# A change to a kernel

A Trainium2 kernel in raw Bass for eight cores. Each change is traced through the code before it is run; then its result is given, and at the end why.

## The inputs

From the reference program:

~~~python
kernel_name = 'mk_seq_preln_d1_jaxref_2048_b43df5'
~~~

The reference program's inputs, by name, type and shape, before any split over the cores:

~~~text
L0_attn_x: float32 [4, 4096, 2048]
L0_attn_Wq: float32 [2048, 2048]
L0_attn_bq: float32 [2048]
L0_attn_Wk: float32 [2048, 2048]
L0_attn_bk: float32 [2048]
L0_attn_Wv: float32 [2048, 2048]
L0_attn_bv: float32 [2048]
L0_attn_Wo: float32 [2048, 2048]
L0_attn_bo: float32 [2048]
L0_ffn_w_gate: float32 [8192, 2048]
L0_ffn_w_up: float32 [8192, 2048]
L0_ffn_w_down: float32 [2048, 8192]
~~~

## The kernel

This version passes the check below. Parts that the changes do not touch are left out, as marked.

~~~python
import numpy as np
from contextlib import ExitStack
import concourse.bass as bass
import concourse.mybir as mybir
from concourse.bass_utils import run_bass_kernel_spmd
F32 = mybir.dt.float32
BF16 = mybir.dt.bfloat16
FP8 = mybir.dt.float8e4
I32 = mybir.dt.int32
AF = mybir.ActivationFunctionType
ALU = mybir.AluOpType
AX = mybir.AxisListType
D = 2048
S = 4096
NH = 16
DH = 128
DF = 8192
OWN = 2048
NIC = D // 128
NW_OWN = OWN // 512
NW_KV = S // 512
NKB = S // 128
TWO_PI = 2.0 * np.pi
CH = float(np.round(TWO_PI * 2 ** 11) * 2.0 ** -11)
CM = float(np.round((TWO_PI - CH) * 2 ** 25) * 2.0 ** -25)
CL = float(np.round((TWO_PI - CH - CM) * 2 ** 39) * 2.0 ** -39)
CR = float(np.float32(TWO_PI - CH - CM - CL))
IH = float(np.float32(1.0 / TWO_PI))
IL = float(np.float32(1.0 / TWO_PI - IH))
PH = float(np.float32(np.pi / 2))
PM2 = float(np.float32(np.pi / 2 - PH))
PL2 = float(np.float32(np.pi / 2 - PH - PM2))
PIM = float(np.nextafter(np.float32(np.pi), np.float32(0.0)))
MAGIC = float(3 * 2 ** 51)
RND = float(3 * 2 ** 22)
SCALE = float(np.float32(1.0 / np.sqrt(128.0)))
class _RInst:
    __slots__ = ("incs",)
    def __init__(self):
        self.incs = []
    def then_inc(self, sem, val=1):
        self.incs.append((sem, val))
        return self
class Rec:
    FUSE = ("tensor_tensor", "tensor_scalar", "scalar_tensor_tensor", "tensor_copy",
            "tensor_reduce", "reciprocal", "memset", "activation")
    def __init__(self, name):
        self.name = name
        self.ops = []
        self.seen = {}
    def _op(self, meth, *a, **k):
        inst = _RInst()
        self.ops.append((meth, a, k, inst))
        return inst
    def __getattr__(self, meth):
        if meth.startswith("_") or meth in ("name", "ops", "seen", "replay"):
            raise AttributeError(meth)
        return lambda *a, **k: self._op(meth, *a, **k)
# ... lines 59 to 78 left out
    def __init__(self, h, name):
        self.h = h
        self.name = name
        self.v = 0
    def inc(self, inst, n=1):
        inst.then_inc(self.h, n)
        self.v += n
        return self.v
def build_program(upto=99):
    nc = bass.Bass("TRN2", target_bir_lowering=False)
    d_xkv = nc.dram_tensor("xkv", [S, D], F32, kind="ExternalInput")
    d_WqT = nc.dram_tensor("WqT", [D, D], F32, kind="ExternalInput")
    d_WkT = nc.dram_tensor("WkT", [D, D], F32, kind="ExternalInput")
    d_WvT = nc.dram_tensor("WvT", [D, D], F32, kind="ExternalInput")
    d_WoT = nc.dram_tensor("WoT", [D, D], F32, kind="ExternalInput")
    d_bqT = nc.dram_tensor("bqT", [128, NH], F32, kind="ExternalInput")
    d_bkT = nc.dram_tensor("bkT", [128, NH], F32, kind="ExternalInput")
    d_bqS = nc.dram_tensor("bqS", [128, NH], F32, kind="ExternalInput")
    d_bkS = nc.dram_tensor("bkS", [128, NH], F32, kind="ExternalInput")
    d_bvb = nc.dram_tensor("bvb", [128, D], F32, kind="ExternalInput")
    d_bob = nc.dram_tensor("bob", [128, D], F32, kind="ExternalInput")
    d_wgT = nc.dram_tensor("wgT", [D, DF], F32, kind="ExternalInput")
    d_wuT = nc.dram_tensor("wuT", [D, DF], F32, kind="ExternalInput")
    d_wdT = nc.dram_tensor("wdT", [DF, D], F32, kind="ExternalInput")
    d_qpos = nc.dram_tensor("qpos", [1, OWN], F32, kind="ExternalInput")
    d_pos = nc.dram_tensor("pos", [1, NKB + 128], F32, kind="ExternalInput")
    d_kpos = nc.dram_tensor("kpos", [128, NKB], F32, kind="ExternalInput")
    d_jcol = nc.dram_tensor("jcol", [128, 1], F32, kind="ExternalInput")
    d_sgn = nc.dram_tensor("sgn", [128, 1], F32, kind="ExternalInput")
    d_ident = nc.dram_tensor("ident", [128, 128], F32, kind="ExternalInput")
    d_out = nc.dram_tensor("out", [OWN, D], F32, kind="ExternalOutput")
    d_xlnkv = nc.dram_tensor("xlnkv", [S, D], BF16)
    d_qT = nc.dram_tensor("qTd", [D, OWN], BF16)
    d_kT = nc.dram_tensor("kTd", [D, S], BF16)
    d_v = nc.dram_tensor("vd", [NH, 128, NKB, 128], BF16)
    d_x1 = nc.dram_tensor("x1d", [OWN, D], F32)
    d_xint = nc.dram_tensor("xintd", [OWN, D], BF16)
    d_h = nc.dram_tensor("hd", [NW_OWN, DF // 512, 128, 2048], F32)
    d_w0 = nc.dram_tensor("w0d", [16, 128, 1024], FP8)
    d_wdt = nc.dram_tensor("wdtd", [4, 8, 128, 4096], FP8)
    Y = Rec("sync")
    T = Rec("tensor")
    V = Rec("vector")
    Sc = Rec("scalar")
    G = Rec("gpsimd")
    RECS = [Y, T, V, Sc, G]
    st = ExitStack()
    sems = []
    def mksem(name):
        s = Sem(st.enter_context(nc.semaphore(name)), name)
        sems.append(s)
        return s
    sT = mksem("sT")
    sV = mksem("sV")
    sS = mksem("sS")
    sG = mksem("sG")
    dm = {n: mksem("d_" + n) for n in
          ["misc", "x0", "x1", "xt0", "xt1", "w0", "st0", "st1", "q0", "q1",
           "kv0", "kv1", "c0", "c1", "h0", "h1", "o0", "o1", "p0", "p1",
           "g0", "g1", "u0", "u1", "dd0", "dd1", "wr0", "wr1", "wr2", "tn0",
           "tn1", "wa0", "wa1", "wb0", "wb1", "gx0", "gx1", "gs0", "gs1", "gi",
           "W0", "W1", "W2", "xl0", "xl1", "xl2", "ls0", "ls1", "bv", "bv1", "bv2", "kv2", "kv3", "tw", "ts", "wg0", "wg1", "wg2", "wg3", "l0", "l1", "l2", "hs0", "hs1", "hs2", "wd0", "wd1", "wd2", "wd3",
           "xi0", "xi1", "xi2", "xi3", "ob0", "ob1", "ob2", "ob3", "vs0", "vs1", "vs2", "vs3",
           "r0", "r1", "r2"] + [f"t{w}" for w in range(8)]}
    def wait(rec, *toks):
        for sem, val in toks:
            if val > rec.seen.get(sem.name, 0):
                rec.seen[sem.name] = val
                rec.wait_ge(sem.h, val)
    def barrier_all():
        for r in RECS:
            wait(r, *[(s, s.v) for s in sems])
    sb = lambda name, shape, dt: st.enter_context(nc.sbuf_tensor(name, shape, dt))
# ... lines 152 to 163 left out
    sbA = lambda name, shape, dt: pA.enter_context(nc.sbuf_tensor(name, shape, dt))
# ... lines 165 to 170 left out
    sb01 = lambda name, shape, dt: p01.enter_context(nc.sbuf_tensor(name, shape, dt))
    g_sel = sb01("g_sel", [128, 143], BF16)
# ... lines 173 to 183 left out
    big = [st.enter_context(nc.psum_tensor(f"big{i}", [128, 1024], F32)) for i in range(2)]
    pb = [big[i // 2][:, (i % 2) * 512:(i % 2 + 1) * 512] for i in range(4)]
    pb += [st.enter_context(nc.psum_tensor(f"pb{i}", [128, 512], F32))[:] for i in (4, 5)]
    prel = [(sT, 0)] * 8
    def vop(meth, *a, **k):
        wait(V, (sV, sV.v))
        return sV.inc(getattr(V, meth)(*a, **k))
    def sop(meth, *a, **k):
        wait(Sc, (sS, sS.v))
        return sS.inc(getattr(Sc, meth)(*a, **k))
    def gop(meth, *a, **k):
        wait(G, (sG, sG.v))
        return sG.inc(getattr(G, meth)(*a, **k))
    def top(meth, *a, **k):
        return sT.inc(getattr(T, meth)(*a, **k))
    gop("memset", g_ones_row[:], 1.0)
# ... lines 200 to 217 left out
    def kv_of(n):
        if n <= LAST3:
            b = (n % 3) * 6144
            return kvR[:, b:b + 3072], kvR[:, b + 3072:b + 6144], n % 3
        b = ((n - LAST3 - 1) % 2) * 8192
        return kvR[:, b:b + 4096], kvR[:, b + 4096:b + 8192], 3 + (n - LAST3 - 1) % 2
    def load_head(n):
# ... lines 225 to 236 left out
        W = 1024 * (t + 1)
# ... lines 238 to 243 left out
    with ExitStack() as p1:
        sb1 = lambda name, shape, dt: p1.enter_context(nc.sbuf_tensor(name, shape, dt))
        banks = pb + [p1.enter_context(nc.psum_tensor(f"p1b{i}", [128, 512], F32))[:]
# ... lines 247 to 252 left out
        vo = [sb1(f"p1_vo{i}", [128, 512], BF16)[:] for i in range(2)]
# ... lines 254 to 264 left out
        NEARLY = 28
        xslot = [b % 3 if b < NEARLY else b % 2 for b in range(NKB)]
        lslot = [b % 2 if b < NEARLY else 0 for b in range(NKB)]
        def x_load(b):
            xsem[xslot[b]].inc(Sc.dma_start(xb[xslot[b]], d_xkv.ap()[b * 128:(b + 1) * 128, :]),
                               16)
        def x_load_after(b):
            later = [c for c in range(b + 1, NKB) if xslot[c] == xslot[b]]
            if later:
                x_load(later[0])
# ... lines 275 to 282 left out
        def bv_load(g, *frees):
            wait(Y, *frees)
            bvsem[g].inc(Y.dma_start(bvbuf[g], d_bvb.ap()[:, g * 512:(g + 1) * 512]), 16)
            return (bvsem[g], bvsem[g].v)
# ... lines 287 to 290 left out
        KQ = [(k, g) for k in ("k", "q") for g in range(8)]
        WV = [W0f, W1f, W2f, W1f]
        WSRC = {"v": d_WvT, "k": d_WkT, "q": d_WqT}
# ... lines 294 to 299 left out
        def W_load(u, *frees):
            wait(G, *frees)
            cw = 512 if u[0] == "v" else 256
            for part in range(4):
                src = WSRC[u[0]].ap()[part * 512:(part + 1) * 512,
                                      u[1] * cw:(u[1] + 1) * cw].rearrange(
                    "(c p) o -> p c o", p=128)
                dst = wbuf[u][:, part * 4 * cw:(part + 1) * 4 * cw].rearrange(
                    "p (c o) -> p c o", c=4)
                wsm[u].inc(G.dma_start(dst, src), 16)
            wtok[u] = (wsm[u], wsm[u].v)
# ... lines 311 to 316 left out
        wait(T, (sV, sV.v), memtok)
        top("matmul", banks[7][:, 0:1], g_ones_row[:], g_c127[:], start=True, stop=True)
        wait(T, misctok)
        top("matmul", banks[6][:, 0:128], g_ones_row[:], qposr, start=True, stop=True)
        wait(V, (sT, sT.v), misctok)
        vop("tensor_copy", g_rec127[:], banks[7][:, 0:1])
# ... lines 323 to 331 left out
        def ln_stats(b):
            sl = xslot[b]
            st3 = lnS[:, (b % 3) * 32:(b % 3 + 1) * 32]
            wait(V, (xsem[sl], xsem[sl].v))
            for i in range(4):
                sV.inc(V.bn_stats(st3[:, i * 6:(i + 1) * 6], xb[sl][:, i * 512:(i + 1) * 512]))
            vop("bn_aggr", st3[:, 24:26], st3[:, 0:24])
            vop("tensor_scalar", st3[:, 26:27], st3[:, 25:26], 1e-5, None, ALU.add)
            wait(Sc, (sV, sV.v))
            sop("activation", st3[:, 27:28], st3[:, 26:27], AF.Ln)
            sop("activation", st3[:, 28:29], st3[:, 27:28], AF.Exp, bias=0.0, scale=-0.5)
            return (sS, sS.v)
        def ln_norm(b, rtok):
            sl = xslot[b]
            so = lslot[b]
            st3 = lnS[:, (b % 3) * 32:(b % 3 + 1) * 32]
            wait(V, rtok)
            vop("scalar_tensor_tensor", st3[:, 29:30], st3[:, 24:25], -1.0, st3[:, 28:29],
                ALU.mult, ALU.mult)
# ... lines 351 to 359 left out
        def turn(b):
            so = lslot[b]
            x3 = xT[b // 4][:].rearrange("p (c t) -> p c t", c=NIC)
            toks = []
            wait(T, lntok[b], identtok)
            for half in range(2):
# ... lines 366 to 373 left out
                if half == 0:
                    wait(Sc, (sT, sT.v), *x7free[b // 4])
                    sS.inc(Sc.activation(dst, src, AF.Identity))
                    toks.append((sS, sS.v))
                else:
                    wait(V, (sT, sT.v), *x7free[b // 4])
                    sV.inc(V.tensor_copy(dst, src))
                    toks.append((sV, sV.v))
                tfree[half] = toks[-1]
            lfree[so] = (sT, sT.v)
            xttok[b] = toks
        x7free = {w: [] for w in range(NW_KV)}
        vsem = [dm["vs0"], dm["vs1"], dm["vs2"], dm["vs3"]]
        vfree = [None] * 4
        nbank = [0]
        nvo = [0]
        vlast = {}
        def v_unit(b, g):
# ... lines 392 to 395 left out
            wait(T, wtok[("v", g)], *xttok[b], bankfree[bk])
            for ic in range(NIC):
                m = T.matmul(banks[bk], xT[w][:, ic * 512 + (b % 4) * 128:
                                              ic * 512 + (b % 4 + 1) * 128],
                             wb[:, ic * 512:(ic + 1) * 512],
                             start=(ic == 0), stop=(ic == NIC - 1))
            sT.inc(m)
            vlast[g] = (sT, sT.v)
            e = nvo[0] % (4 if g < 2 else 2)
            nvo[0] += 1
            wait(V, (sT, sT.v), bvtok[g])
            if vfree[e]:
                wait(V, vfree[e])
            sV.inc(V.tensor_tensor(vo[e], banks[bk], bvbuf[g], ALU.add))
            bankfree[bk] = (sV, sV.v)
            wait(Y, (sV, sV.v))
            vsem[e].inc(Y.dma_start(
                d_v.ap()[g * 4:(g + 1) * 4, :, b, :].rearrange("h p d -> p h d"),
                vo[e].rearrange("p (h d) -> p h d", h=4)), 16)
            vfree[e] = (vsem[e], vsem[e].v)
        for b in range(NKB + 2):
            if b < NKB:
# ... lines 418 to 438 left out
        for mi, (wd, Rr, Cc) in enumerate([(d_wgT, D, DF), (d_wuT, D, DF)]):
            for ti in range(Rr // 128):
                for c in range(Cc // 1024):
                    items.append((mi, wd.ap()[ti * 128:(ti + 1) * 128, c * 1024:(c + 1) * 1024]))
        wsem = [dm["wb0"], dm["wb1"]]
        wfree = [(sV, sV.v)] * 2
        wi = [0]
        wpend = []
        def wa_load():
            k = wi[0]
            if k >= len(items):
                return
            wi[0] += 1
            sl = k % 2
            wait(Y, wfree[sl])
            wsem[sl].inc(Y.dma_start(wat[sl], items[k][1]), 16)
            wpend.append((k, (wsem[sl], wsem[sl].v)))
        def wa_reduce():
            if not wpend:
# ... lines 458 to 477 left out
        def wa_step():
            wa_reduce()
# ... lines 480 to 489 left out
        NT = NKB + 128
        def tables():
# ... lines 492 to 500 left out
            wait(T, tok, bankfree[bk], postok)
            top("matmul", banks[bk][:, 0:1], g_ones_row[:], tsm[0:1, 1:2], start=True, stop=True)
            top("matmul", banks[bk][:, 128:128 + NT], g_ones_row[:], posr, start=True,
                stop=True)
            wait(Sc, (sT, sT.v))
# ... lines 506 to 553 left out
        def table_block(b, which):
            sinP, cosP = ttab[:, NKB:NT], ttab[:, NT + NKB:2 * NT]
            tab, c0 = (Ctab, 0) if which == 0 else (Stab, 64)
            out = tab[:, b * 128:(b + 1) * 128]
            vop("tensor_scalar", out, cosP, tbase[:, c0 + b:c0 + b + 1], None, ALU.mult)
            vop("scalar_tensor_tensor", out, sinP, tbase[:, c0 + 32 + b:c0 + 33 + b], out,
                ALU.mult, ALU.add)
        bvtok[2] = bv_load(2, vfree[2], vfree[3])
        tsteps, tdone, tabq = tables(), [], list(range(NKB))
        for g in (2, 3):
# ... lines 564 to 566 left out
            for b in range(NKB):
                v_unit(b, g)
                wa_step()
                if g == 2:
                    if not tdone and next(tsteps, 1):
                        tdone.append(1)
                    for _ in range(2 if tdone else 0):
                        if tabq:
                            table_block(tabq.pop(0), 0)
                else:
                    table_block(b, 1)
            while g == 2 and tabq:
                table_block(tabq.pop(0), 0)
        vend = (sV, sV.v)
        qs = [W1f[:, i * 512:(i + 1) * 512] for i in range(2)]
        t1 = [W1f[:, 1024 + i * 512:1536 + i * 512] for i in range(2)]
        t2 = W1f[:, 2048:2560]
        ro = [W1f[:, 2560 + i * 256:2816 + i * 256].bitcast(BF16) for i in range(3)]
        sq = [W1f[:, 3328 + i * 256:3584 + i * 256].bitcast(BF16) for i in range(3)]
        ones128 = bvt[:, 256:384]
        nmk, nmq = bvt[:, 0:128], bvt[:, 128:256]
        vop("memset", bvt[:, 0:256], 0.0)
        vop("memset", ones128, 1.0)
        identf = bvt[:, 384:512]
        wait(V, identtok)
        vop("tensor_copy", identf, g_ident[:])
        nmtok = (sV, sV.v)
        pN = banks[7]
        pNfree = [(sV, sV.v)]
        qsfree = [(sV, sV.v)] * 2
        rofree = [[(sV, sV.v)]] * 3
        sqfree = [(sV, sV.v)] * 3
        rsem = [dm["r0"], dm["r1"], dm["r2"]]
        ropeq = []
        sqq = []
        normq = []
        wait(Sc, vend)
        def rope_tail():
            i, kind, h, w, nw, qtok, bk = ropeq.pop(0)
            e, e3 = i % 2, i % 3
            bT, bs = (g_bkT, g_bkS) if kind == "k" else (g_bqT, g_bqS)
            c0 = w * 512 if kind == "k" else w * 1024
            wait(V, qtok)
            sV.inc(V.scalar_tensor_tensor(t1[e], banks[bk], bT[:, h:h + 1],
                                          Ctab[:, c0:c0 + 512], ALU.add, ALU.mult))
            bankfree[bk] = (sV, sV.v)
            vop("scalar_tensor_tensor", t2, qs[e], bs[:, h:h + 1], Stab[:, c0:c0 + 512],
                ALU.add, ALU.mult)
            qsfree[e] = (sV, sV.v)
            wait(V, *rofree[e3])
            vop("tensor_tensor", ro[e3], t1[e], t2, ALU.add)
            rtok = (sV, sV.v)
            wait(Y, rtok)
            dst = d_kT if kind == "k" else d_qT
            rsem[e3].inc(Y.dma_start(
                dst.ap()[h * 128:(h + 1) * 128, w * 512:(w + 1) * 512], ro[e3]), 16)
            sqq.append((i, kind, h, w, nw, rtok, (rsem[e3], rsem[e3].v)))
        def square():
            i, kind, h, w, nw, rtok, dtok = sqq.pop(0)
            e3 = i % 3
            wait(Sc, rtok, sqfree[e3])
            sS.inc(Sc.activation(sq[e3], ro[e3], AF.Square))
            rofree[e3] = [dtok, (sS, sS.v)]
            normq.append((i, kind, h, w, nw, (sS, sS.v)))
        def norm():
            i, kind, h, w, nw, stok = normq.pop(0)
            e3 = i % 3
            wait(T, stok)
            if w == 0:
                wait(T, pNfree[0])
            top("matmul", pN, g_sel[:, 15 - w:143 - w], sq[e3],
                start=(w == 0), stop=(w == nw - 1))
            sqfree[e3] = (sT, sT.v)
            if w == nw - 1:
                wait(V, (sT, sT.v))
                nm = nmk if kind == "k" else nmq
                vop("tensor_reduce", nm[0:16, h:h + 1], pN[0:16, :], AX.X, ALU.max)
                pNfree[0] = (sV, sV.v)
        i = 0
        wlast = {}
        wait(V, vlast[3])
        wait(Sc, vlast[3])
        for gi, u in enumerate(KQ):
            kind, g = u
            wb = wbuf[u]
            nw = NW_KV if kind == "k" else NW_OWN
            if gi + 1 < len(KQ):
                W_load(KQ[gi + 1], vend if gi == 0 else wlast[gi - 1])
            if gi == 10:
                stored = [(s, s.v) for s in rsem + vsem]
            if gi == 12:
                wait(Y, wlast[7], *stored)
                for n in range(3):
                    load_head(n)
            for hh in range(2):
                h = g * 2 + hh
                for w in range(nw):
                    xw = w if kind == "k" else 2 * w
                    bk = nbank[0] % 7
                    nbank[0] += 1
                    wait(T, wtok[u], bankfree[bk])
                    for ic in range(NIC):
                        m = T.matmul(banks[bk], wb[:, ic * 256 + hh * 128:
                                                   ic * 256 + (hh + 1) * 128],
                                     xT[xw][:, ic * 512:(ic + 1) * 512],
                                     start=(ic == 0), stop=(ic == NIC - 1))
                    sT.inc(m)
                    mtok = (sT, sT.v)
                    e = i % 2
                    wait(Sc, mtok, qsfree[e])
                    sS.inc(Sc.activation(qs[e][0:64, :], banks[bk][64:128, :], AF.Identity))
                    sS.inc(Sc.activation(qs[e][64:128, :], banks[bk][0:64, :], AF.Identity))
                    qtok = (sS, sS.v)
                    ropeq.append((i, kind, h, w, nw, qtok, bk))
                    if len(ropeq) > 1:
                        rope_tail()
                    if len(sqq) > 1:
                        square()
                    if len(normq) > 1:
                        norm()
                    wa_step()
                    i += 1
            wlast[gi] = (sT, sT.v)
        while ropeq:
            rope_tail()
        while sqq:
            square()
        while normq:
            norm()
        while wpend:
            wa_reduce()
        wait(T, (sV, sV.v), *[bankfree[b] for b in (3, 4)])
        for j, nm in enumerate((nmk, nmq)):
            sT.inc(T.transpose(banks[3 + j][:, 0:128], nm, identf))
            wait(V, (sT, sT.v))
            vop("tensor_reduce", g_nB[0:16, j:j + 1], banks[3 + j][0:16, 0:16], AX.X, ALU.max)
        wait(Sc, (sV, sV.v))
        sop("activation", g_nB[0:16, 0:2], g_nB[0:16, 0:2], AF.Ln)
        wait(V, (sS, sS.v))
        vop("tensor_tensor", g_nB[0:16, 2:3], g_nB[0:16, 0:1], g_nB[0:16, 1:2], ALU.add)
        wait(Sc, (sV, sV.v))
        sop("activation", g_nB[0:16, 3:4], g_nB[0:16, 2:3], AF.Exp, bias=0.0, scale=0.5)
        wait(V, (sS, sS.v))
        vop("tensor_scalar", g_Bd[0:16, :], g_ident[0:16, 0:16], g_nB[0:16, 3:4], -SCALE,
            ALU.mult, ALU.mult)
        wait(T, (sV, sV.v), bankfree[5])
        top("matmul", banks[5][:, 0:NH], ones128, g_Bd[:], start=True, stop=True)
        wait(V, (sT, sT.v))
        vop("tensor_copy", g_negB[:], banks[5][:, 0:NH])
# ... lines 716 to 719 left out
    NTB = OWN // 128
    with ExitStack() as p2:
        p2l = ExitStack()
        p2r = ExitStack()
        sb2 = lambda name, shape, dt: p2l.enter_context(nc.sbuf_tensor(name, shape, dt))
        sb3 = lambda name, shape, dt: p2r.enter_context(
            nc.sbuf_tensor(name, shape, dt, side="right"))
        sbk = lambda name, shape, dt: p2.enter_context(
            nc.sbuf_tensor(name, shape, dt, side="right"))
        pb67 = [st.enter_context(nc.psum_tensor(f"p2b{i}", [128, 512], F32)) for i in (6, 7)]
# ... lines 730 to 738 left out
        xres = [sb3(f"p2_xr{i}", [128, D], F32) for i in range(2)]
        Wosb = sb3("p2_Wo", [128, NIC * D], BF16)
        ctxT1 = sb3("p2_ctxT1", [128, NH * 512], BF16)
        ctxT = [ctxT0, ctxT1]
        NEB = 4
        LAG = 3
# ... lines 745 to 747 left out
        two = sb2("p2_two", [128, 1024], FP8)
        wsem = dm["w0"]
        wopart = [0]
        def wo_load(parts):
            for _ in range(parts):
                if wopart[0] < 16:
                    part = wopart[0]
                    wopart[0] += 1
                    wsem.inc(G.dma_start(Wosb[:, part * D:(part + 1) * D],
                                         d_WoT.ap()[part * 128:(part + 1) * 128, :]), 16)
        dm["misc"].inc(Y.dma_start(g_bob[:], d_bob.ap()), 16)
        bobtok = (dm["misc"], dm["misc"].v)
        def pairs_of(t):
            diag = [(8 * t + j, 8 * t + 4 + j, j * 128) for j in range(4)]
            full = [(2 * i, 2 * i + 1, None) for i in range(4 * t)]
            return [p for i in range(4) for p in (diag[i:i + 1] + full[i:i + 1])] + full[4:]
# ... lines 764 to 775 left out
        xifree = []
        xistored = {}
        lndone = []
        xrtok = {}
# ... lines 780 to 788 left out
            def add_bo():
                if tb not in xrtok:
                    wait(G, tok, bobtok)
                    xrtok[tb] = (sG, gop("tensor_tensor", xres[sl][:], xres[sl][:], g_bob[:],
                                         ALU.add))
            return add_bo
        def ln2(tb):
# ... lines 796 to 800 left out
            def store_x1():
                wait(G, (sV, sV.v))
                x1sem[sl].inc(G.dma_start(d_x1.ap()[tb * 128:(tb + 1) * 128, :], x1[:]), 16)
            def stats(i):
                def f():
                    if i == 0:
                        store_x1()
                    vop("bn_stats", bst[:, i * 6:(i + 1) * 6], x1[:, i * 512:(i + 1) * 512])
                return f
            def aggr():
                vop("bn_aggr", bag[sl][:], bst[:])
                vop("tensor_scalar", rs[sl][:], var, 1e-5, None, ALU.add)
                wait(Sc, (sV, sV.v))
                sop("activation", rs[sl][:], rs[sl][:], AF.Ln)
                sop("activation", rs[sl][:], rs[sl][:], AF.Exp, bias=0.0, scale=-0.5)
            def fmax():
                vop("tensor_reduce", mx, x1[:], AX.X, ALU.max)
            def fmin():
                vop("tensor_reduce", mn, x1[:], AX.X, ALU.min)
            def cols():
                vop("tensor_tensor", a, mx, mean, ALU.subtract)
                vop("tensor_tensor", b, mean, mn, ALU.subtract)
                vop("tensor_tensor", a, a, b, ALU.max)
                wait(V, (sS, sS.v))
                vop("tensor_tensor", a, a, rs[sl][:], ALU.mult)
                vop("tensor_scalar", a, a, 1e-5, None, ALU.max)
                vop("tensor_scalar", g_sxinv[:, tb:tb + 1], a, g_rec127[:], None, ALU.mult)
                vop("reciprocal", b, g_sxinv[:, tb:tb + 1])
                vop("tensor_tensor", s6, rs[sl][:], b, ALU.mult)
                vop("tensor_tensor", s7, mean, s6, ALU.mult)
                vop("tensor_scalar", s7, s7, -1.0, None, ALU.mult)
            def scale():
                if tb < 12:
                    wait(V, (x1sem[sl], x1sem[sl].v))
                    vop("tensor_scalar", x1[:], x1[:], s6, s7, ALU.mult, ALU.add)
                else:
                    wait(Sc, (x1sem[sl], x1sem[sl].v), (sV, sV.v))
                    sop("activation", x1[:], x1[:], AF.Identity, bias=s7, scale=s6)
            def rnd():
                wait(V, *xifree, *([(sS, sS.v)] if tb >= 12 else []))
                vop("tensor_scalar", xib[:], x1[:], RND, -RND, ALU.add, ALU.add)
                x1free[sl] = [(sV, sV.v)]
                wait(G, (sV, sV.v))
                xisem.inc(G.dma_start(d_xint.ap()[tb * 128:(tb + 1) * 128, :], xib[:]), 16)
                xifree[:] = [(xisem, xisem.v)]
                xistored[tb] = (xisem, xisem.v)
            return [stats(0), stats(1), stats(2), stats(3), aggr, fmax, fmin, cols, scale, rnd,
                    lambda: lndone.append(tb)]
        def wo_group(w, g, bank):
            tbl, dmc = g // 4, g % 4
            tb = w * 4 + tbl
            def mm(c):
                def f():
                    if c == NH - 1:
                        wait(T, ctxdone[(w, NH - 1)])
                    if c == 0:
                        wait(T, (wsem, wsem.v), ctxdone[(w, NH - 2)])
                        if bank in wofree:
                            wait(T, wofree[bank])
                    m = T.matmul(WOB[bank],
                                 ctxT[w % 2][:, c * 512 + tbl * 128:c * 512 + (tbl + 1) * 128],
                                 Wosb[:, c * D + dmc * 512:c * D + (dmc + 1) * 512],
                                 start=(c == 0), stop=(c == NH - 1))
                    if c == NH - 1:
                        sT.inc(m)
                        if g == 15:
                            ctxTfree[w % 2] = (sT, sT.v)
                        evac()
                return f
            def evac():
                while dmc == 0 and tb >= 2 and tb - 2 not in lndone:
                    vq.pop(0)()
                if tb not in xrtok:
                    pend.pop(tb)()
                wait(V, (sT, sT.v), xrtok[tb], *(x1free[tb % 2] if dmc == 0 else []))
                vop("tensor_tensor", x1b[tb % 2][:, dmc * 512:(dmc + 1) * 512], WOB[bank],
                    xres[tb % 2][:, dmc * 512:(dmc + 1) * 512], ALU.add)
                wofree[bank] = (sV, sV.v)
                if dmc == 3:
                    xrfree[tb % 2] = (sV, sV.v)
                    vq.extend(ln2(tb))
                    nxt = xr_load(tb + 2)
                    if nxt:
                        pend[tb + 2] = nxt
                        vq.append(nxt)
            return [mm(c) for c in range(NH)]
        WOB = {0: psum_o[:], 1: pb[0], 2: pb[1], 3: pb[2], 4: pb[3]}
# ... lines 888 to 891 left out
        def groups_at(t, h):
            if t == 1:
                return 0 if h < 4 else 1 + (h % 3 == 0)
            return 0 if h == 0 else 1 + (h == NH - 1)
        steps = []
        for n, (t, h) in enumerate(heads):
            pl = pairs_of(t)
            for i, pr in enumerate(pl):
                steps.append((n, t, h, i, len(pl), pr))
        done = []
        epi = []
        def consume(g):
# ... lines 904 to 924 left out
            if i == np_ - 1:
                hdone[n] = (sT, sT.v)
                epi.append((n, t, h, (sT, sT.v)))
        def epilogue():
            n, t, h, tok = epi.pop(0)
# ... lines 930 to 950 left out
        def tern0(j, step):
# ... lines 952 to 963 left out
            else:
# ... lines 965 to 969 left out
                wait(G, (sV, sV.v))
                dm["ts"].inc(G.dma_start(d_w0.ap()[j], two[:]), 16)
                tstok[0] = (dm["ts"], dm["ts"].v)
        for g in range(len(steps) + LAG):
            if g < len(steps):
                n, t, h, i, np_, (ka, kb, c0) = steps[g]
                if t == NW_OWN - 1 and 1 <= h <= 8 and i % 8 in (0, 4, 6):
# ... lines 977 to 982 left out
                if i == 0:
                    fillrate = -(-4 * len(fillq) // (3 * np_))
                bank = big[g % 2]
                wait(T, scfree[g % 2])
# ... lines 987 to 1003 left out
                if c0 is not None:
# ... lines 1005 to 1008 left out
                    etok = (sV, sV.v)
                done.append(etok)
                for _ in range(fillrate):
                    if fillq:
# ... lines 1013 to 1020 left out
            if MEAN0 <= g < MEAN0 + 16:
# ... lines 1022 to 1027 left out
                elif hop == 3:
                    wait(T, mtok)
                    top("matmul", psum_o[0:1, 0:1], col, g_ones_col[:], start=True, stop=True)
                    wait(V, (sT, sT.v))
                    vop("tensor_scalar", tot, psum_o[0:1, 0:1], 1.0 / (D * DF), 1e-5, ALU.mult,
                        ALU.max)
                    mtok = (sV, sV.v)
                elif hop == 6:
                    wait(T, mtok)
                    top("matmul", psum_o[:, 0:1], g_ones_row[:], tot, start=True, stop=True)
                    wait(V, (sT, sT.v))
                    for t_s, f in zip(wstats[mi], (-1.0, 0.5, -0.5)):
                        vop("tensor_scalar", t_s[:], psum_o[:, 0:1], f, None, ALU.mult)
                    wofree[0] = (sV, sV.v)
            if vq and (g >= len(steps) or steps[g][5][2] is None):
                vq.pop(0)()
        wofree.update({b: scfree[0] for b in (1, 2)})
        wofree.update({b: scfree[1] for b in (3, 4)})
        attn = [(s, s.v) for s in (sT, sS, sV)] + [tstok[0]]
        p2l.close()
        pA.close()
        NFW = DF // 512
        NTOK = OWN // 128
        pbx = pb + [p[:] for p in pb67]
        p4 = st.enter_context(ExitStack())
        sb4 = lambda name, shape, dt: p4.enter_context(nc.sbuf_tensor(name, shape, dt))
        ones128 = sb4("p4_ones", [128, 128], F32)
        identf = sb4("p4_identf", [128, 128], F32)
        diag = [sb4(f"p4_diag{i}", [128, 128], F32) for i in range(4)]
        hacc = sb4("p4_hacc", [128, OWN], F32)
        colg = sb4("p4_colg", [128, NTOK], F32)
        colu = sb4("p4_colu", [128, NTOK], F32)
        p4f = ExitStack()
        sbf = lambda name, shape, dt: p4f.enter_context(nc.sbuf_tensor(name, shape, dt))
        wg0 = sbf("p4_wg0", [128, 2 * NIC * 512], FP8)
        wgt, wut = [wg0[:, 0:8192]], [wg0[:, 8192:16384]]
        xiT = [sbf(f"p4_xiT{w}", [128, NIC * 512], BF16) for w in range(2)]
        Cg = sbf("p4_Cg", [128, OWN], F32)
        for e in (Y, G, V, Sc):
            wait(e, *attn)
        for j in range(16):
            ob = (wgt, wut)[j % 2][0]
            dm["dd1"].inc(Y.dma_start(ob[:, (j // 2) * 1024:(j // 2 + 1) * 1024], d_w0.ap()[j]),
                          16)
        w0tok = (dm["dd1"], dm["dd1"].v)
        gop("memset", ones128[:], 1.0)
        gop("memset", hacc[:], 0.0)
        hacctok = (sG, sG.v)
        vop("tensor_copy", identf[:], g_ident[:])
        xts = [dm["xt1"], dm["h0"], dm["x0"], dm["x1"]]
        xtok = {}
        def xi_load(w):
            wait(Y, xistored[4 * w + 3])
            for ic in range(NIC):
                xts[w].inc(Y.dma_start(
                    xiT[w][:, ic * 512:(ic + 1) * 512],
                    d_xint.ap()[w * 512:(w + 1) * 512, ic * 128:(ic + 1) * 128],
                    transpose=True), 16)
            xtok[w] = (xts[w], xts[w].v)
        def row_prep(col):
            for b in range(4):
                vop("tensor_scalar", diag[b][:], identf[:], col[:, b:b + 1], None, ALU.mult)
            return (sV, sV.v)
        def row_mm(bank, *free):
            wait(T, hacctok, *free)
            for b in range(4):
                m = T.matmul(pbx[bank][:, b * 128:(b + 1) * 128], ones128[:], diag[b][:],
                             start=True, stop=True)
            sT.inc(m)
        def gate_row(w, bank):
            wait(V, (sT, sT.v))
            vop("tensor_copy", Cg[:, w * 512:(w + 1) * 512], pbx[bank][:])
        def gate_cols(w):
            c = slice(w * 4, w * 4 + 4)
            vop("tensor_scalar", colg[:, c], g_sxinv[:, c], swn_g[:], None, ALU.mult)
            vop("tensor_scalar", colu[:, c], g_sxinv[:, c], swn_u[:], None, ALU.mult)
            return row_prep(colg[:, c])
        rowfree = [ctxfree[0], ctxfree[1]]
        xi_load(0)
        xi_load(1)
        for g in range(16):
            if g % 4 == 0 and g < 12:
                dtok = gate_cols(g // 4)
            for f in wo_group(3, g, g % 5):
                f()
            if g % 4 == 2 and g < 12:
                row_mm(4 + (g // 4) % 2, dtok, rowfree[(g // 4) % 2])
            if g % 4 == 3 and g < 12:
                gate_row(g // 4, 4 + (g // 4) % 2)
                rowfree[(g // 4) % 2] = (sV, sV.v)
            for _ in range(3):
                if vq:
                    vq.pop(0)()
        wodone = [(sT, sT.v), (sV, sV.v), (sS, sS.v)] + [(xs, xs.v) for xs in xsem]
        p2r.close()
        sbr = lambda name, shape, dt: p2r.enter_context(
            nc.sbuf_tensor(name, shape, dt, side="right"))
        if True:
            xiT += [sbr(f"p4_xiT{w}", [128, NIC * 512], BF16) for w in (2, 3)]
            wfb = [sbr(f"p4_wf{i}", [128, 2048], F32) for i in range(3)]
            wpb = sbr("p4_wp", [128, 2048], BF16)
            wg1 = sbr("p4_wg1", [128, 2 * NIC * 512], FP8)
            wgt.append(wg1[:, 0:8192])
            wut.append(wg1[:, 8192:16384])
            wdb = [sbr(f"p4_wdb{i}", [128, 2048], FP8) for i in range(2)]
            hb = [sbr(f"p4_hb{i}", [128, 512], F32) for i in range(3)]
            tgb = [sbr(f"p4_tg{i}", [128, 512], F32) for i in range(2)]
            abb = [sbr(f"p4_ab{i}", [128, 512], F32) for i in range(2)]
            for e in (Y, G, V, Sc):
                wait(e, *wodone)
            xi_load(2)
            sgb = [sbr(f"p4_sg{i}", [128, 512], F32) for i in range(2)]
            wlsem = [dm["tn0"], dm["tn1"], dm["wr0"]]
# ... lines 1141 to 1144 left out
            def w_load(src, k):
                sl = k % 3
                if wlfree[sl]:
                    wait(Y, wlfree[sl])
                wlsem[sl].inc(Y.dma_start(wfb[sl][:].rearrange("p (c o) -> p c o", c=src.shape[1])
                                          if len(src.shape) == 3 else wfb[sl][:], src), 16)
                return (wlsem[sl], wlsem[sl].v)
            def tern_a(k, ltok, tau):
                wait(V, ltok, (sV, sV.v))
                vop("tensor_scalar", wpb[:], wfb[k % 3][:], tau[:], None, ALU.is_gt)
            def tern_b(k, out, ntau, free):
                if free:
                    wait(V, free)
                vop("scalar_tensor_tensor", out, wfb[k % 3][:], ntau[:], wpb[:],
                    ALU.is_lt, ALU.subtract, saturate=False)
                wlfree[k % 3] = (sV, sV.v)
            def stripe_jobs(fw):
                slf = fw % 2
                jobs = []
                for grp in range(4):
                    for wT, ob, tau, ntau in [(d_wgT, wgt[slf], tau_g, ntau_g),
                                              (d_wuT, wut[slf], tau_u, ntau_u)]:
                        src = wT.ap()[grp * 512:(grp + 1) * 512,
                                      fw * 512:(fw + 1) * 512].rearrange(
                            "(c p) o -> p c o", p=128)
                        jobs.append((src, ob[:, grp * 2048:(grp + 1) * 2048], tau, ntau,
                                     None))
                return jobs
            def down_jobs(fw):
                jobs = []
                for ti in range((fw - 7) * 8, (fw - 6) * 8) if 7 <= fw < 15 else ():
                    jobs.append((d_wdT.ap()[ti * 128:(ti + 1) * 128, :], wdb[ti % 2][:],
                                 tau_d, ntau_d, ti))
                return jobs
# ... lines 1179 to 1187 left out
            def mean_load():
                k = wmn[0]
                if k < DF // 128:
                    wmn[0] += 1
                    if wmfree[k % 2]:
                        wait(G, wmfree[k % 2])
                    wmsem[k % 2].inc(G.dma_start(wmb[k % 2][:],
                                                 d_wdT.ap()[k * 128:(k + 1) * 128, :]), 16)
                    wmq.append((k, (wmsem[k % 2], wmsem[k % 2].v)))
            def mean_sum():
                if wmq:
                    k, tok = wmq.pop(0)
                    wait(Sc, tok)
                    sS.inc(Sc.activation(wmb[k % 2][:], wmb[k % 2][:], AF.Abs,
                                         accum_out=wmcol[:, k:k + 1]))
                    wmfree[k % 2] = (sS, sS.v)
                    mean_load()
            def mean_down(bank, free):
                wait(V, wmfree[0], wmfree[1])
                vop("tensor_reduce", wmean[:, 0:1], wmcol[:], AX.X, ALU.add)
                wait(T, (sV, sV.v), free)
                top("matmul", pbx[bank][:, 0:1], ones128[:], wmean[:, 0:1], start=True,
                    stop=True)
                wait(V, (sT, sT.v))
                vop("tensor_scalar", wmean[:, 1:2], pbx[bank][:, 0:1], 1.0 / (D * DF), 1e-5,
                    ALU.mult, ALU.max)
                vop("tensor_scalar", swn_d[:], wmean[:, 1:2], -1.0, None, ALU.mult)
                vop("tensor_scalar", tau_d[:], wmean[:, 1:2], 0.5, None, ALU.mult)
                vop("tensor_scalar", ntau_d[:], wmean[:, 1:2], -0.5, None, ALU.mult)
            queue = []
            loaded = []
            def feed_load():
                if queue:
                    k = job[0]
                    job[0] += 1
                    j = queue.pop(0)
                    loaded.append((k, j, w_load(j[0], k)))
            stripefree = [None, None]
            def tern_first():
                k, (src, out, tau, ntau, ti), ltok = loaded[0]
                tern_a(k, ltok, tau)
# ... lines 1229 to 1244 left out
            sttok = {}
            sttok[0] = w0tok
            last15 = []
            w3 = 0
# ... lines 1249 to 1257 left out
            def row_max():
                e, w, tok = late.pop(0)
                ha = hacc[:, w * 512:(w + 1) * 512]
                wait(V, tok, accfree[w])
                sV.inc(V.tensor_tensor(ha, ha, abb[e][:], ALU.max))
                abfree[e] = accfree[w] = (sV, sV.v)
# ... lines 1264 to 1270 left out
            QG = [(w, g) for w in range(NW_OWN) for g in range(16)]
            ql = []
            nq = [0]
            def hq_of(w, g):
                return hqt[(w * 4 + g // 4) % 6][:, (g % 4) * 2048:(g % 4 + 1) * 2048]
            def q_load():
                k = len(ql)
                if k < len(QG):
                    sl = k % 3
                    if lfree[sl]:
                        wait(G, lfree[sl])
                    wait(G, *htoks[QG[k]])
                    lsem[sl].inc(G.dma_start(wfb[sl][:], d_h.ap()[QG[k][0], QG[k][1]]), 16)
                    ql.append((lsem[sl], lsem[sl].v))
            def q_do(*frees):
                k = nq[0]
                nq[0] += 1
                w, g = QG[k]
                sl = k % 3
                wait(V, ql[k])
                hv = wfb[sl][:].rearrange("p (a t) -> p a t", a=4)
                fb = Fb[:, w * 512:(w + 1) * 512].unsqueeze(1).broadcast_to([128, 4, 512])
                vop("tensor_tensor", hv, hv, fb, ALU.mult)
                wait(V, *frees)
                vop("tensor_scalar", hq_of(w, g), wfb[sl][:], RND, -RND, ALU.add, ALU.add)
                lfree[sl] = qtok[(w, g)] = (sV, sV.v)
# ... lines 1297 to 1316 left out
            def h_row(w, bank, dtok, free):
                row_mm(bank, dtok, free)
                wait(V, (sT, sT.v))
                vop("tensor_copy", Fb[:, w * 512:(w + 1) * 512], pbx[bank][:])
                return (sV, sV.v)
# ... lines 1322 to 1326 left out
            def wd_load():
                k = len(wl)
                if k < len(wq):
                    w, dmc, c = wq[k]
                    sl = k % 4
                    if wdfree2[sl]:
                        wait(Y, wdfree2[sl])
                    wdsem[sl].inc(Y.dma_start(wds[sl], d_wdt.ap()[dmc, c]), 16)
                    wl.append((wdsem[sl], wdsem[sl].v))
            for fw in range(NFW):
                slf = fw % 2
                if fw + 1 < NFW:
                    queue += stripe_jobs(fw + 1)
                queue += down_jobs(fw)
                while queue and len(loaded) < 3:
                    feed_load()
                units = [(fs, w) for fs in range(4) for w in range(NW_OWN)]
                if fw in (0, NFW - 1):
                    units.sort(key=lambda u: u[1])
                if True:
                    for u, (fs, w) in enumerate(units):
# ... lines 1348 to 1363 left out
                        while vq and i < 12:
                            vq.pop(0)()
                            if len(vq) % 3 == 0:
                                break
                        if fw == 0 and w3 is not None and not vq:
                            if w3 == 0:
                                xi_load(3)
                                dtok = gate_cols(3)
                            elif w3 == 3:
# ... lines 1373 to 1380 left out
                        wait(T, xtok[w], sttok[fw], bankfree[bg])
                        for ic in range(NIC):
                            mm = T.matmul(pbx[bg][:],
                                          wgt[slf][:, ic * 512 + fs * 128:
                                                   ic * 512 + (fs + 1) * 128],
                                          xiT[w][:, ic * 512:(ic + 1) * 512],
                                          start=(ic == 0), stop=(ic == NIC - 1))
                        gtok = (sT, sT.inc(mm))
                        wait(T, bankfree[bu])
                        for ic in range(NIC):
                            mm = T.matmul(pbx[bu][:],
                                          wut[slf][:, ic * 512 + fs * 128:
                                                   ic * 512 + (fs + 1) * 128],
                                          xiT[w][:, ic * 512:(ic + 1) * 512],
                                          start=(ic == 0), stop=(ic == NIC - 1))
                        utok = (sT, sT.inc(mm))
                        e = i % 2
# ... lines 1398 to 1515 left out
def _finalize(nc, st, RECS):
    with nc.Block() as block:
        block.sync(lambda e: RECS[0].replay(e))
        block.tensor(lambda e: RECS[1].replay(e))
        block.vector(lambda e: RECS[2].replay(e))
        block.scalar(lambda e: RECS[3].replay(e))
        block.gpsimd(lambda e: RECS[4].replay(e))
    st.close()
    return nc
def build(upto=99):
    nc, st, RECS = build_program(upto)
    return _finalize(nc, st, RECS)
def own_index(par):
    return np.concatenate([np.arange(128 * g, 128 * (g + 1)) for g in range(par, NKB, 2)])
def kv_index(par):
    blocks = []
    for t in range(NW_OWN):
        for q in (par, 1 - par):
            blocks += [8 * t + 2 * j + q for j in range(4)]
    return np.concatenate([np.arange(128 * g, 128 * (g + 1)) for g in blocks])
def host_inputs(inputs):
# ... lines 1537 to 1564 left out
    jcol = np.tile(np.arange(64, dtype=np.float32), 2).reshape(128, 1)
# ... lines 1566 to 1582 left out
def kernel(**inputs):
    in_maps = host_inputs(inputs)
    nc = build()
    res = run_bass_kernel_spmd(nc, in_maps, core_ids=list(range(8)))
    out = np.empty((4, S, D), np.float32)
    for c in range(8):
        b, par = c // 2, c % 2
        out[b, own_index(par)] = np.asarray(res.results[c]["out"])
    return out
~~~

## The check

Each version is built for the chip and then run in the instruction-level simulator with its race detector on. The run must end, and the outputs must be finite and agree with the reference within bounds. A version can fail by a data race, a semaphore race, a deadlock, NaN or inf, wrong values, a read of memory that it has not written, or a refusal by the build. The simulator fills memory that was never written with NaN and refuses most reads of bytes that still belong to an earlier tile. The race detector takes semaphore waits and drains, with what follows from them, as order. Queue order serves between TensorE's matmuls and transposes, except in the row-tile case below; on another engine it does not order a compute instruction's write after an earlier compute instruction's read, whatever the distance. It also counts as data races, when nothing orders them, two engines on one PSUM bank and 32-partition quadrant, reads included; two matmuls from different row tiles of one tiling mode into one bank and quadrant; and two Pool instructions in which different Q7 cores both read or both write the same 16 partitions, the cores being counted from each operand's start partition. A wait on an engine's compute instruction covers its earlier compute instructions. Most reads of SBUF or PSUM bytes last written under another tensor's name are refused, padding included.

## Change 1, to the kernel above

~~~diff
--- before.py
+++ after.py
@@ -1076,10 +1076,10 @@
         vop("tensor_copy", identf[:], g_ident[:])
         xts = [dm["xt1"], dm["h0"], dm["x0"], dm["x1"]]
         xtok = {}
-        def xi_load(w):
-            wait(Y, xistored[4 * w + 3])
-            for ic in range(NIC):
-                xts[w].inc(Y.dma_start(
+        def xi_load(w, q=Y, part=range(NIC)):
+            wait(q, xistored[4 * w + 3])
+            for ic in part:
+                xts[w].inc(q.dma_start(
                     xiT[w][:, ic * 512:(ic + 1) * 512],
                     d_xint.ap()[w * 512:(w + 1) * 512, ic * 128:(ic + 1) * 128],
                     transpose=True), 16)
@@ -1104,12 +1104,12 @@
             return row_prep(colg[:, c])
         rowfree = [ctxfree[0], ctxfree[1]]
         xi_load(0)
-        xi_load(1)
         for g in range(16):
             if g % 4 == 0 and g < 12:
                 dtok = gate_cols(g // 4)
             for f in wo_group(3, g, g % 5):
                 f()
+            xi_load(1, Sc, [g])
             if g % 4 == 2 and g < 12:
                 row_mm(4 + (g // 4) % 2, dtok, rowfree[(g // 4) % 2])
             if g % 4 == 3 and g < 12:
~~~

### Trace

1. Hunks.
   - Hunk 1: `xi_load(w, q=Y, part=range(NIC))` takes the issuing queue and the chunk list as arguments. It touches `xiT[w]`, `d_xint`, `xts[w]` and `xtok[w]`.
   - Hunk 2: `xi_load(1)` is removed before the loop. `xi_load(1, Sc, [g])` is added after each `wo_group(3, g, g % 5)`, on the scalar queue with semaphore `dm["h0"]`.

2. Are all 16 chunks still loaded, each once? NIC = 2048/128 = 16 and g runs 0..15. Trip 0 writes `xiT[1][:, 0:512]` from d_xint rows 512..1023, columns 0..127. Trip 7 writes 3584:4096 from columns 896..1023. Trip 15 writes 7680:8192 from columns 1920..2047. Together they cover the same bytes as the removed call, with no overlap. `xi_load(0)`, `xi_load(2)` and `xi_load(3)` take the defaults, so they are unchanged.

3. Does the token reach the full count? `Sem.inc` adds 16 per call, so `dm["h0"]` rises by 256 over the loop. `xtok[w] = (xts[w], xts[w].v)` is rewritten on each trip, and trip 15 leaves the full value. The first printed consumer is `wait(T, xtok[w], sttok[fw], bankfree[bg])` in the fw loop, recorded later. Several transfers in flight share the semaphore, but no partial value is waited for, so the full total means every chunk has landed.

4. Is the DRAM source written first, as seen by the scalar queue? `wait(q, xistored[4 * w + 3])` now emits on Sc for xistored[7]. That key existed when the old call stood before the loop, so there is no lookup failure. `rnd` stores `xib`, then `xifree` makes V wait for that store before the next rounding, so the stores of rows 4..7 are serialized. The value for tb = 7 therefore implies tb 4, 5 and 6. After trip 0 `seen` suppresses the repeat, which is sound because Sc is one stream and its wait stays in force. Later stores of tb 8..15 touch other rows of `d_xint`.

5. Are the destination bytes free from the scalar side? `xiT[1]` is on the left, allocated after `p2l.close()` and `pA.close()`. The line `for e in (Y, G, V, Sc): wait(e, *attn)` includes Sc, and `attn` holds sT, sS, sV and the ternary store token. Earlier key/value loads are consumed by TensorE, and those loads come after `wait(Y, wlast[7], *stored)`, so Sc inherits that order through sT. The inner loads of load_head are left out and are not guessed at. The right-side close and `xi_load(2)` do not share these bytes.

6. Can the scalar queue deadlock? The only wait added on Sc is for a store of tb = 7, recorded before the loop, whose own scalar operations precede it in Sc order. Nothing in the loop feeds it. The later `activation` operations of `ln2` for tb 12..15 are only delayed by issue time. No cycle forms.

7. Is the operand legal? A DMA transpose must be issued from SP or ACT, which the DMA page of the Trainium skill states; Sc is ACT. The dtype is BF16, the destination is SBUF, and the 512 by 128 shape is as before. Sc already issues `Sc.dma_start` in `x_load`. No space is added.

8. Do two transpose streams overlap? `xi_load(0)` puts 16 transposes on Y, and Sc issues its first at g = 0 with no wait on `xts[0]`. At the end, `xi_load(2)` on Y waits for `wodone`, which holds sT, sV, sS and the `xsem` values, not `dm["h0"]`. So SP and ACT transposes can be in flight together at both ends. The Trainium skill's DMA page says this silently corrupts both destinations on the chip.

9. Would the check see it? The destinations are disjoint (`xiT[0]`, `xiT[1]`, `xiT[2]`), the sources are only read, and each semaphore has its own waiter, so no shared byte is unordered. The corruption is a crossbar effect outside the memory accesses. The check as described runs in a simulator, and its listed hazards name PSUM banks, row tiles and Pool cores, not crossbar streams. This is a real hardware fault but not evidently one that this check meets; it remains the main uncertainty.

10. Weighing: addresses, counts, waits and legality close. The riskiest new access is the scalar-queue write of `xiT[1]`, closed by `wait(e, *attn)` for Sc and `wait(q, xistored[4 * w + 3])`. The unserialized transpose streams would matter on silicon. The forecast is a pass in the simulator, with the reservation of step 9.

Verdict before the run: it passes the check (chance of passing: 69 in 100).

### Result

The version failed with a data race.

~~~text
RaceCondition: Serialization hazard (transpose DMA then transpose DMA): the earlier instruction completes at semaphore $118 >= 80 and engine SP has only waited for $118 >= 0 when the current instruction issues; two descriptor streams (different issuing engines or SWDGE queues) may have crossbar transposes in flight at the same time. On trn2 both complete with status ok while whole source rows can land in the wrong columns of both destinations. Make that engine wait for the value the earlier instruction completes at, its full completion count: a smaller count, or waiting only until the earlier instruction has issued, is not enough.
Earlier instruction:
I-36103 : ACT DmaTransposeAnt out=[dt.bfloat16@p4_xiT1_set+2048:[[8192, 128], [1, 512]]] in=[dt.bfloat16@xintd_set+1049088:[[2048, 512], [1, 128]]] tile_src_rows=16 tile_src_cols=128  update:S[d_h0]+=16
Current instruction:
I-1516 :  SP DmaTransposeAnt out=[dt.bfloat16@p4_xiT0_set:[[8192, 128], [1, 512]]] in=[dt.bfloat16@xintd_set:[[2048, 512], [1, 128]]] tile_src_rows=16 tile_src_cols=128  update:S[d_xt1]+=16
~~~

## Trying a fix

Step 8 found this fault. ACT's `xiT[1]` chunk 4, complete at $118 (`d_h0`) >= 80, meets SP's first `xiT[0]` transpose. `xi_load` must make Sc wait for `xtok[0]` before load 1, and Y for `xtok[1]` before load 2.

~~~diff
--- before.py
+++ after.py
@@ -1079,4 +1079,6 @@
         def xi_load(w, q=Y, part=range(NIC)):
             wait(q, xistored[4 * w + 3])
+            if w in (1, 2):
+                wait(q, xtok[w - 1])
             for ic in part:
                 xts[w].inc(q.dma_start(
~~~

Each handover between the SP and ACT streams now waits for the full count: `xtok[0]` is final before load 1 and `xtok[1]` before load 2. Load 3 follows load 2 on SP. The new risk is a deadlock, but `xi_load(0)` needs only work recorded before it, and SP needs nothing from load 2 to let the loop finish. A left-out transpose on another queue remains possible, though the passing kernel makes it unlikely. Chance of passing: 88 in 100.

The patched version passed the check.

The run confirms that the two full-count waits satisfy the check and bring no deadlock; the patched version was not run on a chip. The patch cures the fault and keeps the change: load 1 still issues chunk by chunk from `Sc`. It gives up the overlap of load 1 with loads 0 and 2. No run tested either handover alone, so the need for the `xtok[1]` wait rests on the code.

## Why change 1 failed

The deciding rule is the DMA page of the Trainium skill: the later stream's first transpose must wait for the earlier stream's full completion count. Before the change, the printed `xi_load` transposes all issued from `Y`, so they were one stream and needed no wait between them. The hazard is real on the chip: that page reports silent corruption of both destinations on trn2.

The trace in hindsight. Step 9 went wrong. It took the detector to see only shared bytes, because its "listed hazards name PSUM banks, row tiles and Pool cores". That list is introduced by "It also counts" and does not claim to be complete. With step 8 in hand, a failure was the better forecast.

Step 10 repeats the error when it says that waits close. Step 8 holds. The message has ACT first, since record order across queues is not execution order.

Step 8's other overlap, ACT against `xi_load(2)`, was real by the code but is not the pair reported. The patched version closes both, with `xtok[0]` waited for on `Sc` and `xtok[1]` on `Y`.

To carry over. When a change moves some DMA transposes to another issuing engine, check that each stream's first transpose after a handover waits for the other stream's full completion count, even where sources and destinations share no bytes.
